# A change to a kernel

A Trainium2 kernel in raw Bass. Each change is traced through the code before it is run; then its result is given, and at the end why.

## The inputs

From the reference program:

~~~python
kernel_name = 'mk_xattn_seq_d4_seqx_r8_bc9e06'
~~~

The reference program's inputs, by name, type and shape:

~~~text
x: float32 [32, 64, 256]
ctx_2048: float32 [32, 64, 256]
mask_1x1xSxS2_fc1: float32 [1, 1, 64, 64]
mask_Bx1xSxS2_ff1: float32 [32, 1, 64, 64]
L0_xattn_w_qk: float32 [64, 64]
L0_xattn_w_v: float32 [64, 64]
L0_xattn_b_v: float32 [64]
L0_xattn_w_t: float32 [64, 64]
L0_xattn_b_t: float32 [64]
L1_xattn_ln1_s: float32 [256]
L1_xattn_ln1_b: float32 [256]
L1_xattn_w_qkv: float32 [256, 768]
L1_xattn_b_qkv: float32 [768]
L1_xattn_w_ao: float32 [256, 256]
L1_xattn_b_ao: float32 [256]
L1_xattn_ln2_s: float32 [256]
L1_xattn_ln2_b: float32 [256]
L1_xattn_w_q: float32 [256, 256]
L1_xattn_b_q: float32 [256]
L1_xattn_w_kv: float32 [256, 512]
L1_xattn_b_kv: float32 [512]
L1_xattn_w_co: float32 [256, 256]
L1_xattn_b_co: float32 [256]
L1_xattn_ln3_s: float32 [256]
L1_xattn_ln3_b: float32 [256]
L1_xattn_w1: float32 [256, 1024]
L1_xattn_b1: float32 [1024]
L1_xattn_w2: float32 [1024, 256]
L1_xattn_b2: float32 [256]
L2_xattn_ln1_s: float32 [256]
L2_xattn_ln1_b: float32 [256]
L2_xattn_w_qkv: float32 [256, 768]
L2_xattn_b_qkv: float32 [768]
L2_xattn_w_ao: float32 [256, 256]
L2_xattn_b_ao: float32 [256]
L2_xattn_ln2_s: float32 [256]
L2_xattn_ln2_b: float32 [256]
L2_xattn_w_q: float32 [256, 256]
L2_xattn_b_q: float32 [256]
L2_xattn_w_kv: float32 [256, 512]
L2_xattn_b_kv: float32 [512]
L2_xattn_w_co: float32 [256, 256]
L2_xattn_b_co: float32 [256]
L2_xattn_ln3_s: float32 [256]
L2_xattn_ln3_b: float32 [256]
L2_xattn_w1: float32 [256, 1024]
L2_xattn_b1: float32 [1024]
L2_xattn_w2: float32 [1024, 256]
L2_xattn_b2: float32 [256]
L3_xattn_ln1_w: float32 [256]
L3_xattn_ln1_b: float32 [256]
L3_xattn_ln2_w: float32 [256]
L3_xattn_ln2_b: float32 [256]
L3_xattn_maa_x: float32 [256]
L3_xattn_maa_w1: float32 [256, 160]
L3_xattn_maa_w2: float32 [5, 32, 256]
L3_xattn_maa_stack: float32 [5, 256]
L3_xattn_time_decay: float32 [256]
L3_xattn_decay_w1: float32 [256, 64]
L3_xattn_decay_w2: float32 [64, 256]
L3_xattn_faaaa: float32 [32, 8]
L3_xattn_Wr: float32 [256, 256]
L3_xattn_Wk: float32 [256, 256]
L3_xattn_Wv: float32 [256, 256]
L3_xattn_Wg: float32 [256, 256]
L3_xattn_Wo: float32 [256, 256]
L3_xattn_gn_w: float32 [256]
L3_xattn_gn_b: float32 [256]
L3_xattn_ffn_maa_k: float32 [256]
L3_xattn_ffn_maa_r: float32 [256]
L3_xattn_ffn_Wk: float32 [256, 256]
L3_xattn_ffn_Wr: float32 [256, 256]
L3_xattn_ffn_Wv: float32 [256, 256]
~~~

## The kernel

This version passes the check below. Parts that the changes do not touch are left out, as marked.

~~~python
from contextlib import ExitStack
import numpy as np
import concourse.bass as bass
from concourse import mybir
F32 = mybir.dt.float32
ALU = mybir.AluOpType
ACT = mybir.ActivationFunctionType
AX = mybir.AxisListType.X
P = 128
B, S, D = 32, 64, 256
T = B * S
NP = 4
GT = NP * P
GB = GT // S
# ... lines 15 to 29 left out
NMAA, RMAA, RDEC = 5, 32, 64
SETS = {"first": 3, "middle": 3, "last": 4}
# ... lines 32 to 40 left out
WL, WL_SETS, WL_COLS = packed(first=(("qk", 2 * D), ("v", D)), middle=(("ao", D), ("k2", D), ("v2", D), ("q2", D)),
                              last=(("co", D), ("w1", DFF)))
VL, VL_SETS, VL_COLS = packed(first=(("ln1_s", 2), ("ln1_b", 2), ("bq", 4), ("bk", 2)),
                              middle=(("ln2_s", 2), ("ln2_b", 2), ("bq2", 4), ("bk2", 2)),
                              last=(("ln3_s", 2), ("ln3_b", 2), ("b1", NJ)))
RL, RL_SETS, RL_COLS = packed(first=(("bv", D),), middle=(("bao", D), ("bv2", D), ("bco", D)), last=(("b2", D),))
# ... lines 47 to 56 left out
def build(nc, io):
    ctx = ExitStack()
    with ctx:
        def sb(name, *shape):
            return ctx.enter_context(nc.sbuf_tensor(name, [P, *shape], F32))
        ps = ctx.enter_context(nc.psum_tensor("ps", [P, 8, 512], F32))
        x_mid = nc.dram_tensor("x_mid", [T, D], F32, kind="Internal").ap()
        sem = lambda n: ctx.enter_context(nc.semaphore(n))
# ... lines 65 to 70 left out
        area = sb("area", max(sum(map(size, sizes_b.values())), sum(map(size, sizes_c.values()))))
        weights = {"ident": sb("ident", P)}
# ... lines 73 to 104 left out
def phase_a(nc, io, ps, w, x_mid, ld_b, ld_set):
    ctx = ExitStack()
    with ctx:
# ... lines 108 to 123 left out
        t_ps, gate_ok, keep_ok, out_ok = sem("t_ps"), sem("gate_ok"), sem("keep_ok"), sem("out_ok")
# ... lines 125 to 130 left out
        def _(sp):
# ... lines 132 to 140 left out
            with sp.Fori(0, NG - 1) as it:
# ... lines 142 to 145 left out
                sp.wait_ge(out_ok, NP * it + NP)
# ... lines 147 to 149 left out
            sp.wait_ge(out_ok, NP * NG)
# ... lines 151 to 153 left out
        def _(pool):
            pool.dma_start(w["ident"][:, :], io["ident"]).then_inc(ld_b, 16)
# ... lines 156 to 158 left out
            with pool.Fori(0, NG) as it:
                pool.wait_ge(out_free, it + 1)
                for p in range(NP):
                    pool.wait_ge(gate_ok, NP * it + p + 1)
                    pool.tensor_tensor(x_out[:, p, :], x_keep[:, p, :], gate[:, p % 2, :], ALU.add).then_inc(out_ok, 1)
# ... lines 164 to 222 left out
        def _(act):
            act.wait_ge(ld_w, 16 * 3)
            with act.Fori(0, NG) as it:
# ... lines 226 to 230 left out
                def exps(p):
# ... lines 232 to 234 left out
                    for i in range(4):
                        a = act.activation(att[:, p % 2, i, :], ps[:, EN + 2 * (p % 2) + i // 2, (i % 2) * D:(i % 2 + 1) * D],
                                           ACT.Exp, bias=neg_max[:, p, i:i + 1], accum_out=row_sum[:, p, i:i + 1])
                    a.then_inc(exp_ok, 1)
                def relu(p):
                    act.wait_ge(t_ps, NP * it + p + 1)
                    if p >= 2:
                        act.wait_ge(out_ok, NP * it + p - 1)
                    act.activation(gate[:, p % 2, :], ps[:, TPS, 0:D], ACT.Relu, bias=bt[:, 0:1]).then_inc(gate_ok, 1)
# ... lines 244 to 257 left out
        def _(dve):
            dve.wait_ge(ld_w, 16 * 3)
            with dve.Fori(0, NG) as it:
# ... lines 261 to 265 left out
                def values(p):
                    dve.wait_ge(xv_ps, NP * it + p + 1)
                    dve.tensor_tensor(xv_b[:, p % 2, :].rearrange("q (j c) -> q j c", j=2),
                                      ps[:, XV, 0:D].rearrange("q (j c) -> q j c", j=2),
                                      bv[:, :].unsqueeze(1).broadcast_to([P, 2, P]), ALU.add).then_inc(xvb_ok, 1)
# ... lines 271 to 293 left out
                values(0)
                for p in range(NP):
                    row_max(p)
                    scale_values(p)
                    if p + 1 < NP:
                        values(p + 1)
# ... lines 300 to 302 left out
def phase_b(nc, io, ps, w, x_mid, ld_b, ld_c, ld_set):
    ctx = ExitStack()
    with ctx:
# ... lines 306 to 315 left out
        bn, mv, var, rstd, xc = sb("bn", NP, 6), sb("mv", NP, 2), sb("var", NP), sb("rstd", NP), sb("xc", NP, D)
        minus_half, gate_mark = sb("minus_half", NP), sb("gate_mark", 1)
        hT = sb("hT", NC, GT)
        qM = [w["self_q"], sb("cross_q", NC, GB, 2, S)]
# ... lines 320 to 331 left out
        q_ps, q_ok, k_ps, k_low_ok, k_high_ok, v_ps, v_ok = (sems(2, n) for n in ("q_ps", "q_ok", "k_ps", "k_low_ok", "k_high_ok", "v_ps", "v_ok"))
        bn_ok, mv_ok, var_ok, rstd_ok, xc_ok = (sems(2, n) for n in ("bn_ok", "mv_ok", "var_ok", "rstd_ok", "xc_ok"))
        ln_ps, h_ok, bias_ok = sems(3, "ln_ps"), sems(3, "h_ok"), sems(3, "bias_ok")
# ... lines 335 to 338 left out
        m_ps, out_ok = sem("m_ps"), sem("out_ok")
# ... lines 340 to 342 left out
        def weight(n, c, a=0, b=None):
            lo, hi = WL[n]
            return w["wl"][:, c, lo + a:hi if b is None else lo + b]
        def vec(n, i, f=slice(0, P)):
            return w["vl"][f, VL[n][0] + i:VL[n][0] + i + 1]
# ... lines 348 to 351 left out
        def after(engine, semaphore, count):
            if not (isinstance(count, int) and count == 0):
                engine.wait_ge(semaphore, count)
        SC, PT, CX, YB = 0, 2, 4, 6
        CT, OUT = CX, CX + 1
        block = ctx.enter_context(nc.Block())
        @block.sync
        def _(sp):
# ... lines 360 to 364 left out
            def load_mask(n, src):
                sp.wait_ge(cmask_ok, 2 * n)
                for par in range(2):
                    sp.dma_start(raw_mask[par * S:(par + 1) * S, :, :], src).then_inc(ld_mask, 16)
# ... lines 369 to 371 left out
            def store(n, dst):
                sp.wait_ge(out_ok, NP * n + 2 * NP)
# ... lines 374 to 384 left out
            for par in range(2):
                sp.dma_start(raw_mask[par * S:(par + 1) * S, :, :], mask_rows[0]).then_inc(ld_mask, 16)
# ... lines 387 to 398 left out
            sp.wait_ge(q_ok[0], 4 * NG)
            sp.wait_ge(v_ok[0], 2 * NG)
            reload("first")
            load_x(n + 2, rows[0])
            store(n, rows[n])
            mark_ready("first", 1)
# ... lines 405 to 407 left out
            sp.wait_ge(q_ok[1], 4 * NG)
            sp.wait_ge(v_ok[1], 2 * NG)
# ... lines 410 to 430 left out
        def _(pool):
            pool.wait_ge(smask_ok, 2)
            pool.wait_ge(zero_ok, N_ZERO)
            def add_bias(ln, n, p):
                if ln < 2:
                    pool.wait_ge(xc_ok[ln], NP * n + p + 1 if ln == 0 else tile(0, n, p) + 1)
                    x = (x_in, x_cur)[ln]
                    pool.tensor_tensor(x[:, p, :], x[:, p, :], row(("bao", "bco")[ln]), ALU.add).then_inc(bias_ok[ln], 1)
                else:
                    pool.wait_ge(res_ok, tile(1, n, p) + 1)
                    pool.wait_ge(out_ok, NP * n + NP)
                    pool.tensor_tensor(x_mlp[:, p, :], x_cur[:, p, :], row("b2"), ALU.add).then_inc(bias_ok[ln], 1)
# ... lines 443 to 460 left out
            def cross(n, nxt):
# ... lines 462 to 464 left out
                if nxt is not None:
                    pool.wait_ge(ready["middle"], nxt + 1)
                for p in range(NP):
# ... lines 468 to 473 left out
                    if nxt is not None:
                        if p >= 2:
                            add_mask(0, nxt, p - 2)
                        add_bias(0, nxt, p)
                if nxt is None:
# ... lines 479 to 482 left out
            def self_attention(n, last):
                if last is None:
# ... lines 485 to 489 left out
                cubes = ((), (0, 1), (2, 3, 4), (5, 6)) if last is not None else ((),) * NP
                for p in range(NP):
                    if p >= 1:
                        inv_std(0, n, p - 1)
                    elif last is not None:
                        inv_std(1, last, NP - 1)
                    if p + 2 < NP:
                        add_mask(0, n, p + 2)
                    if p == 0 and last is not None:
                        add_bias(2, last, NP - 1)
                    for j in cubes[p][:1]:
                        cube(last, j)
                    if p >= 1:
                        add_bias(1, n, p - 1)
                    for j in cubes[p][1:]:
                        cube(last, j)
                if last is not None:
                    cube(last, NJ - 1)
                inv_std(0, n, NP - 1)
                add_bias(1, n, NP - 1)
            inv_std_first(0)
            self_attention(0, None)
            with pool.Fori(0, TURNS - 1) as it:
                inv_std_first(it + 1)
                cross(it, it + 1)
                self_attention(it + 1, it)
            cross(TURNS - 1, None)
        @block.tensor
# ... lines 518 to 526 stand in the diff
                for b in range(GB // 2):
                    t = (half * GB // 2 + b) * S
                    for odd in range(2):
                        for k in range(NC):
# ... lines 531 to 544 stand in the diff
                    pe.wait_ge(h_ok[0], 2 * n + 2)
                    pe.wait_ge(ready["first"], n + 1)
                project_T("qk", hT, c, q_ps[0])
            def keys_1(n, c):
                pe.wait_ge(q_ok[0], 4 * n + 2 * c + 2)
                project_T("qk", hT, c, k_ps[0], first=D)
            def values_1(n, half):
                pe.wait_ge((k_low_ok, k_high_ok)[half][0], n + 1)
                project_v("v", hT, half, v_ps[0])
            def keys_2(n, c, last):
                if c == 0:
                    pe.wait_ge(ld_enc, 16 * n + 16)
                    pe.wait_ge(ready["middle"], n + 1)
                if last is None:
                    pe.wait_ge(v_ok[0], 2 * n + c + 1)
# ... lines 560 to 578 stand in the diff
                    pe.wait_ge(k_low_ok[a], n + 1)
                    pe.wait_ge(k_high_ok[a], n + 1)
                after(pe, mul_ok, tile(a, n, p))
                for b in range(2):
                    for c in range(NC):
                        mm = pe.matmul(ps[:, SC + b, c * D:(c + 1) * D], qM[a][:, c, 2 * p + b, :, :].rearrange("f h q -> f (h q)"),
                                       kB[a][:, c, 2 * p + b, :, :].rearrange("f r k -> f (r k)"), start=True, stop=True)
                mm.then_inc(sc_ps, 1)
            def probs_T(a, n, p):
                pe.wait_ge(exp_ok, tile(a, n, p) + 1)
                for b in range(2):
                    for i in range(NPP):
                        mm = pe.transpose(ps[:, PT + b, i * P:(i + 1) * P],
                                          sc[:, p % 2, b, 2 * i:2 * i + 2, :].rearrange("q i k -> q (i k)"), w["ident"][:, :])
                    mm.then_inc(pT_ps, 1)
            def times_v(a, n, p):
                if p == 0:
                    pe.wait_ge(v_ok[a], 2 * n + 2)
                pe.wait_ge(pT_ok, 2 * tile(a, n, p) + 2)
                after(pe, c_ok, tile(a, n, p))
                after(pe, res_ok, tile(a, n, p))
                for b in range(2):
                    for i in range(NPP):
                        mm = pe.matmul(ps[:, CX + b, i * 2 * VW:(i + 1) * 2 * VW], pT[:, b, i, :], vP[a][:, 2 * p + b, i, :],
                                       start=True, stop=True)
                mm.then_inc(v_sum_ps, 1)
            def result_T(a, n, p):
                pe.wait_ge(tok_ok, tile(a, n, p) + 1)
                for b in range(2):
                    mm = pe.transpose(ps[:, CT, b * P:(b + 1) * P], c_tok[:, b, :], w["ident"][:, :])
                mm.then_inc(c_ps, 1)
            def out_project(a, n, p):
                if p == 0:
                    pe.wait_ge(ready[("middle", "last")[a]], n + 1)
                pe.wait_ge(c_ok, tile(a, n, p) + 1)
                for par in range(2):
                    mm = pe.matmul(ps[:, OUT, 0:D], cT[:, par, p * P:(p + 1) * P], weight(("ao", "co")[a], par),
                                   start=(par == 0), stop=(par == 1))
                mm.then_inc(o_ps, 1)
            def third_norm_T(n, nxt):
# ... lines 619 to 625 stand in the diff
                    pe.wait_ge(h_ok[2], 2 * n + 2)
                else:
                    pe.wait_ge(sq_ok, NJ * n + j - 1)
                for k in range(NC):
                    mm = pe.matmul(ps[:, YB + j % 2, :], weight("w1", k, j * P, (j + 1) * P), hT[:, k, :],
                                   start=(k == 0), stop=(k == NC - 1))
                mm.then_inc(hid_ps, 1)
            def mlp_out(n, p, nxt):
                if p == 0:
                    pe.wait_ge(g_ok, NJ * n + NJ)
# ... lines 636 to 642 stand in the diff
                mm.then_inc(m_ps, 1)
            def cross(n, nxt):
                beside = nxt is not None
                if beside:
                    first_norm_T(nxt)
                scores(1, n, 0)
                if beside:
                    queries_1(nxt, 0)
                scores(1, n, 1)
                if beside:
                    queries_1(nxt, 1)
                    keys_1(nxt, 0)
                for p in range(NP):
                    probs_T(1, n, p)
                    if p >= 1:
                        out_project(1, n, p - 1)
                    if p + 2 < NP:
                        scores(1, n, p + 2)
                    elif beside and p + 2 == NP:
                        scores(0, nxt, 0)
                    times_v(1, n, p)
                    if beside:
                        if p == 0:
                            keys_1(nxt, 1)
                        elif p + 1 < NP:
                            values_1(nxt, p - 1)
                        else:
                            scores(0, nxt, 1)
                    result_T(1, n, p)
                if not beside:
# ... lines 673 to 675 left out
                    hidden(n, 1)
                    for j in range(2, NJ):
                        hidden(n, j)
                    for p in range(NP):
                        mlp_out(n, p, None)
            def self_attention(n, last):
                beside = last is not None
                if not beside:
                    scores(0, n, 0)
                    scores(0, n, 1)
                for p in range(NP):
                    probs_T(0, n, p)
                    if p >= 1:
                        out_project(0, n, p - 1)
                    elif beside:
                        out_project(1, last, NP - 1)
                    if p + 2 < NP:
                        scores(0, n, p + 2)
                    times_v(0, n, p)
                    if beside:
                        if p == 0:
                            third_norm_T(last, n)
                        else:
                            for j in ((0, 1, 2), (3, 4, 5), (6, 7))[p - 1]:
                                hidden(last, j)
                    result_T(0, n, p)
# ... lines 702 to 713 stand in the diff
            for c in range(2):
                queries_1(0, c)
            for c in range(2):
                keys_1(0, c)
            for half in range(2):
                values_1(0, half)
            self_attention(0, None)
            with pe.Fori(0, TURNS - 1) as it:
                cross(it, it + 1)
                self_attention(it + 1, it)
            cross(TURNS - 1, None)
        @block.scalar
        def _(act):
            act.wait_ge(ld_b, 16 * N_B_CONST)
            act.wait_ge(zero_ok, N_ZERO)
            def norm_out(ln, n):
# ... lines 730 to 741 stand in the diff
                for r in range(NR):
                    f = slice(r * PF, (r + 1) * PF)
                    op = act.activation(kB[a][f, 0, :, r, :], ps[f, YB, :].rearrange("f (b k) -> f b k", k=S), ACT.Identity,
                                        bias=vec(("bk", "bk2")[a], 0, f))
                op.then_inc(k_low_ok[a], 1)
            def exps(a, n, p):
                act.wait_ge(sub_ok, tile(a, n, p) + 1)
                t = sc[:, p % 2, :, :, :].rearrange("q b i k -> q (b i k)")
                act.activation(t, t, ACT.Exp).then_inc(exp_ok, 1)
            def copy_pT(a, n, p):
                for b in range(2):
                    act.wait_ge(pT_ps, 2 * tile(a, n, p) + b + 1)
                    act.activation(pT[:, b, :, :].rearrange("k i q -> k (i q)"), ps[:, PT + b, :], ACT.Copy).then_inc(pT_ok, 1)
            def copy_cT(a, n, p):
                act.wait_ge(c_ps, tile(a, n, p) + 1)
                act.activation(cT[:, :, p * P:(p + 1) * P].rearrange("f h (b q) -> f b h q", b=2),
                               ps[:, CT, 0:D].rearrange("f (b h q) -> f b h q", b=2, h=2), ACT.Copy).then_inc(c_ok, 1)
            def pre_square(n, j):
                act.wait_ge(hid_ps, NJ * n + j + 1)
                if j >= 3:
                    act.wait_ge(g_ok, NJ * n + j - 2)
                act.activation(pre[:, j % 3, :], ps[:, YB + j % 2, :], ACT.Identity, bias=vec("b1", j)).then_inc(pre_ok, 1)
                act.activation(poly[:, j % 3, :], ps[:, YB + j % 2, :], ACT.Square, bias=vec("b1", j)).then_inc(sq_ok, 1)
            def tanh(n, j):
                act.wait_ge(arg_ok, NJ * n + j + 1)
                t = poly[:, j % 3, :]
                act.activation(t, t, ACT.Tanh, scale=GELU_C).then_inc(th_ok, 1)
            def cross(n, nxt):
# ... lines 770 to 779 stand in the diff
                        copy_cT(1, n, p - 1)
                    copy_pT(1, n, p)
                    if p + 1 < NP:
                        exps(1, n, p + 1)
                    elif beside:
                        exps(0, nxt, 0)
                if not beside:
                    copy_cT(1, n, NP - 1)
                    norm_out(2, n)
                    pre_square(n, 0)
                    for j in range(NJ):
                        if j + 1 < NJ:
                            pre_square(n, j + 1)
                        tanh(n, j)
            def self_attention(n, last):
                beside = last is not None
                if not beside:
                    exps(0, n, 0)
                for p in range(NP):
                    if p >= 1:
                        copy_cT(0, n, p - 1)
                    elif beside:
                        copy_cT(1, last, NP - 1)
                    copy_pT(0, n, p)
                    if p + 1 < NP:
                        exps(0, n, p + 1)
# ... lines 806 to 832 left out
                queries(1, n, 0)
                queries(1, n, 1)
            norm_out(0, 0)
            queries(0, 0, 0)
            queries(0, 0, 1)
# ... lines 838 to 844 left out
        def _(dve):
            for a in range(2):
                dve.memset(kB[a][:, :, :, :, :], 0.0).then_inc(zero_ok, 1)
                dve.memset(vP[a][:, :, :, :], 0.0).then_inc(zero_ok, 1)
            dve.wait_ge(zero_ok, 4)
            for a in range(2):
                for odd in range(2):
                    dve.memset(vP[a][odd * S:(odd + 1) * S, :, :, odd * VW + PF:odd * VW + VW], 1.0).then_inc(zero_ok, 1)
            dve.memset(minus_half[:, :], -0.5).then_inc(zero_ok, 1)
            dve.memset(inv_sum[:, :, :], 0.0).then_inc(out_ok, NP)
            dve.wait_ge(zero_ok, N_ZERO)
            dve.wait_ge(ld_b, 16 * N_B_CONST)
            dve.tensor_scalar(self_mul[:, :], w["self_mask"][:, :], HD ** -0.5, None, ALU.mult).then_inc(smask_ok, 1)
            dve.tensor_scalar(self_add[:, :], w["self_mask"][:, :], 10000.0, -10000.0, ALU.mult, ALU.add).then_inc(smask_ok, 1)
            dve.wait_ge(smask_ok, 2)
            def stats(s, count, src, tiles):
                for p in tiles:
                    dve.bn_stats(bn[:, p, :], src[:, p, :]).then_inc(bn_ok[s], 1)
                dve.wait_ge(bn_ok[s], count + tiles[-1] + 1)
                dve.memset(gate_mark[:, :], 0.0)
                for p in tiles:
                    dve.bn_aggr(mv[:, p, :], bn[:, p, :]).then_inc(mv_ok[s], 1)
                for p in tiles:
                    dve.wait_ge(mv_ok[s], count + p + 1)
                    dve.tensor_scalar(var[:, p:p + 1], mv[:, p, 1:2], EPS, None, ALU.add).then_inc(var_ok[s], 1)
            def norm(s, count, src, p):
                dve.wait_ge(rstd_ok[s], count + p + 1)
                dve.tensor_scalar(xc[:, p, :], src[:, p, :], mv[:, p, 0:1], rstd[:, p:p + 1], ALU.subtract, ALU.mult).then_inc(xc_ok[s], 1)
# ... lines 873 to 878 stand in the diff
                dve.wait_ge(k_ps[a], 2 * n + 2)
                for r in range(NR):
                    f = slice(r * PF, (r + 1) * PF)
                    op = dve.tensor_scalar(kB[a][f, 1, :, r, :], ps[f, YB + 1, :].rearrange("f (b k) -> f b k", k=S),
                                           vec(("bk", "bk2")[a], 1, f), None, ALU.add)
                op.then_inc(k_high_ok[a], 1)
            def values(a, n, half):
                dve.wait_ge(v_ps[a], 2 * n + half + 1)
                for odd in range(2):
                    h = slice(odd * S, (odd + 1) * S)
                    r = row(("bv", "bv2")[a])[h, odd * P:(odd + 1) * P]
                    op = dve.tensor_tensor(vP[a][h, 4 * half:4 * half + 4, :, odd * VW:odd * VW + PF],
                                           ps[h, YB + half, :].rearrange("k (b i e) -> k b i e", b=4, e=PF),
                                           r.rearrange("k (i e) -> k i e", e=PF).unsqueeze(1).broadcast_to([S, 4, NPP, PF]), ALU.add)
                op.then_inc(v_ok[a], 1)
            def cross_masks(n):
                dve.wait_ge(ld_mask, 32 * n + 32)
                dve.tensor_scalar(cross_mul[:, :, :], raw_mask[:, :, :], HD ** -0.5, None, ALU.mult).then_inc(cmask_ok, 1)
                dve.tensor_scalar(cross_add[:, :, :], raw_mask[:, :, :], 10000.0, -10000.0, ALU.mult, ALU.add).then_inc(cmask_ok, 1)
                dve.wait_ge(cmask_ok, 2 * n + 2)
            def mask(a, n, p):
                dve.wait_ge(sc_ps, tile(a, n, p) + 1)
                if a == 0:
                    dve.tensor_tensor(sc[:, p % 2, :, :, :].rearrange("q b i k -> q (b i) k"),
                                      ps[:, SC:SC + 2, :].rearrange("q b (i k) -> q (b i) k", k=S),
# ... lines 904 to 908 left out
            def subtract_max(a, n, p):
                dve.wait_ge(add_ok, tile(a, n, p) + 1)
                t = sc[:, p % 2, :, :, :].rearrange("q b i k -> q (b i) k")
                dve.tensor_reduce(neg_max[:, p % 2, :], t, AX, ALU.max, negate=True).then_inc(max_ok, 1)
                dve.wait_ge(max_ok, tile(a, n, p) + 1)
                dve.tensor_tensor(t, t, neg_max[:, p % 2, :].unsqueeze(2).broadcast_to([P, 2 * NPAIR, S]), ALU.add).then_inc(sub_ok, 1)
            def normalize(a, n, p):
                dve.wait_ge(v_sum_ps, tile(a, n, p) + 1)
                pairs = ps[:, CX:CX + 2, 0:NPAIR * VW].rearrange("q b (i v) -> q b i v", v=VW)
                dve.reciprocal(inv_sum[:, :, :], pairs[:, :, :, PF:VW].rearrange("q b i v -> q b (i v)")).then_inc(inv_ok, 1)
                dve.wait_ge(inv_ok, tile(a, n, p) + 1)
                for par in range(2):
                    h = slice(par * S, (par + 1) * S)
                    op = dve.tensor_tensor(c_tok[h, :, :].rearrange("q b (i d) -> q b i d", d=HD),
                                           pairs[h, :, :, par * HD:(par + 1) * HD],
                                           inv_sum[h, :, :].unsqueeze(3).broadcast_to([S, 2, NPAIR, HD]), ALU.mult)
                op.then_inc(tok_ok, 1)
            def residual(a, n, p):
                dve.wait_ge(o_ps, tile(a, n, p) + 1)
                dve.wait_ge(bias_ok[a], NP * n + p + 1)
                if a == 0 and not isinstance(n, int):
# ... lines 930 to 933 left out
            def behind(a, n, p):
                norm(1, tile(a, n, 0), x_cur, p)
            def cubic(n, j):
                dve.wait_ge(sq_ok, NJ * n + j + 1)
                t = poly[:, j % 3, :]
                dve.tensor_scalar(t, t, 0.044715, 1.0, ALU.mult, ALU.add).then_inc(poly_ok, 1)
            def gelu(n, j):
                dve.wait_ge(th_ok, NJ * n + j + 1)
                dve.scalar_tensor_tensor(act_g[:, j, :], poly[:, j % 3, :], 1.0, pre[:, j % 3, :], ALU.add, ALU.mult).then_inc(g_ok, 1)
            def result(n, p):
                if p == 0:
                    dve.wait_ge(out_free, n + 1)
                dve.wait_ge(m_ps, NP * n + p + 1)
                dve.wait_ge(bias_ok[2], NP * n + p + 1)
                dve.scalar_tensor_tensor(x_out[:, p, :], ps[:, YB + p % 2, 0:D], 0.5, x_mlp[:, p, :], ALU.mult, ALU.add).then_inc(out_ok, 1)
            def cross(n, nxt):
                beside = nxt is not None
                if beside:
                    first_norm(nxt)
                mask(1, n, 0)
                mask(1, n, 1)
                subtract_max(1, n, 0)
                subtract_max(1, n, 1)
                if beside:
                    dve.wait_ge(ready["first"], nxt + 1)
                for p in range(NP):
                    if p >= 1:
                        residual(1, n, p - 1)
                    if p + 2 < NP:
# ... lines 963 to 982 stand in the diff
                    cubic(n, 0)
                    for j in range(NJ):
                        if j + 1 < NJ:
                            cubic(n, j + 1)
                        gelu(n, j)
                    for p in range(NP):
                        result(n, p)
            def self_attention(n, last):
                beside = last is not None
                if not beside:
                    mask(0, n, 0)
                    mask(0, n, 1)
                    subtract_max(0, n, 0)
                    subtract_max(0, n, 1)
                for p in range(NP):
                    if p >= 1:
# ... lines 999 to 1004 stand in the diff
                        cubic(last, 2)
                    if beside and p == 3:
                        gelu(last, 3)
                        cubic(last, 5)
                    if p >= 1:
                        behind(0, n, p - 1)
                    elif beside:
                        behind(1, last, NP - 1)
# ... lines 1013 to 1024 stand in the diff
                            gelu(last, 1)
                            cubic(last, 3)
                            gelu(last, 2)
                            cubic(last, 4)
                        elif p == 3:
                            gelu(last, 4)
                            cubic(last, 6)
                            gelu(last, 5)
                if beside:
                    cubic(last, 7)
                    gelu(last, 6)
                residual(0, n, NP - 1)
                dve.wait_ge(ready["middle"], n + 1)
                keys_high(1, n)
# ... lines 1039 to 1049 stand in the diff
            values(0, 0, 0)
            values(0, 0, 1)
            self_attention(0, None)
            with dve.Fori(0, TURNS - 1) as it:
                cross(it, it + 1)
                self_attention(it + 1, it)
            cross(TURNS - 1, None)
def phase_c(nc, io, ps, w, x_mid, ld_c):
    ctx = ExitStack()
    with ctx:
        def sb(name, *shape):
            return ctx.enter_context(nc.sbuf_tensor("c_" + name, [P, *shape], F32))
        def sem(name):
            return ctx.enter_context(nc.semaphore("c_" + name))
        NS = NC * RS
        ORDER = (1, 0, 2, 3, 4)
        OUTS = 11
        PROJ_DONE = (1, 5, 7, 9, 11)
        x_in, x_cur, x_out = sb("x_in", NP, D), sb("x_cur", NP, D), sb("x_out", NP, D)
        s0, prev = sb("s0", NS, GB), sb("prev", 2, NC, GB)
        bn, mv, var, rstd, xc = sb("bn", NP, 6), sb("mv", NP, 2), sb("var", NP), sb("rstd", NP), sb("xc", NP, D)
        gate_mark = sb("gate_mark", 1)
        minus_half, eps = sb("minus_half", NP), sb("eps", 1)
        xn = [sb(f"xn{n}", NC, GB, S + 1) for n in (1, 2)]
        sx, xx = sb("sx", NC, GT), sb("xx", NC, GT)
        maa = sb("maa", 2, GT)
# ... lines 1076 to 1088 left out
        bn_ok, mv_ok, var_ok, rstd_ok, xc_ok, ln_ps, xn_ok = (sem(n) for n in ("bn_ok", "mv_ok", "var_ok", "rstd_ok", "xc_ok", "ln_ps", "xn_ok"))
        state_ok, sx_ok, xx_ok, maa_ps, maa_ok = (sem(n) for n in ("state_ok", "sx_ok", "xx_ok", "maa_ps", "maa_ok"))
        mix_ps, mix_ok, x5_ok, proj_ps = (sem(n) for n in ("mix_ps", "mix_ok", "x5_ok", "proj_ps"))
        dec_ok, dexp_ok, decay_ok, k_ok, v_ok, r_ok, th_ok, gg_ok = (sem(n) for n in ("dec_ok", "dexp_ok", "decay_ok", "k_ok", "v_ok", "r_ok", "th_ok", "gg_ok"))
        ruk_ok, ruk_ps, vb_ps, kv_ok, st_ok, rs_ok, red_ps, bonus_ok, att_ok = (sem(n) for n in ("ruk_ok", "ruk_ps", "vb_ps", "kv_ok", "st_ok", "rs_ok", "red_ps", "bonus_ok", "att_ok"))
        mean_ps, dm_ok, sqr_ok, var_ps, gvar_ok, grstd_ok, nrm_ok, gn_ok, o_ok = (sem(n) for n in ("mean_ps", "dm_ok", "sqr_ok", "var_ps", "gvar_ok", "grstd_ok", "nrm_ok", "gn_ok", "o_ok"))
        o_ps, res_ok, ff_in_ok, kk_ps, relu_ok, kk_ok, rr_ps, rr_ok, ff_ps, ff_ok, out_ok = (sem(n) for n in ("o_ps", "res_ok", "ff_in_ok", "kk_ps", "relu_ok", "kk_ok", "rr_ps", "rr_ok", "ff_ps", "ff_ok", "out_ok"))
        rows = x_mid.rearrange("(g p q) d -> g q p d", p=NP, q=P)
        out_rows = io["out"].rearrange("(g p q) d -> g q p d", p=NP, q=P)
        def weight(n, c, a=0, b=None):
            lo, hi = WC[n]
            return w["wc"][:, c, lo + a:hi if b is None else lo + b]
        def vec(n, c):
            return w["vc"][:, VC[n] + c:VC[n] + c + 1]
# ... lines 1103 to 1108 left out
        def _(sp):
            def store(it):
                sp.wait_ge(out_ok, NP * it + NP)
# ... lines 1112 to 1129 left out
        def _(pool):
            pool.wait_ge(const_ok, 3)
            with pool.Fori(0, NG) as it:
                def inv_std(ln, tiles):
                    pool.wait_ge(var_ok, 2 * NP * it + ln * NP + tiles.stop)
# ... lines 1135 to 1149 left out
        def _(pe):
            pe.wait_ge(ld_c, 16 * N_C_CONST)
            with pe.Fori(0, NG) as it:
                def norm_T(ln):
                    for p in range(NP):
                        pe.wait_ge(xc_ok, 2 * NP * it + ln * NP + p + 1)
                        for c in range(NC):
                            mm = pe.transpose(ps[:, LN + c, p * P:(p + 1) * P], xc[:, p, c * P:(c + 1) * P], w["ident"][:, :])
                    mm.then_inc(ln_ps, 1)
                def mix(n):
                    i = ORDER[n]
                    src, first = (w["maa2a"], RMAA * i) if i < 4 else (w["maa2b"], 0)
                    f = slice(first, first + RMAA)
# ... lines 1163 to 1167 left out
                def bank_free(m):
# ... lines 1169 to 1175 left out
                    else:
                        pe.wait_ge((k_ok, v_ok, r_ok)[(old - 3) // 2], NC * it + (old - 3) % 2 + 1)
                def project(n, name, m0):
                    pe.wait_ge(x5_ok, NMAA * NC * it + n * NC + NC)
                    for c in range(NC):
                        bank_free(m0 + c)
                        for k in range(NC):
                            mm = pe.matmul(ps[:, PROJ + (m0 + c) % 4, :], weight(name, k, c * P, (c + 1) * P), x5[:, n % 2, k, :],
                                           start=(k == 0), stop=(k == NC - 1))
                        mm.then_inc(proj_ps, 1)
                norm_T(0)
                pe.wait_ge(xx_ok, NC * it + NC)
                for i, (rows_, bank) in enumerate(((P, MAA), (RMAA, MAA + 1))):
                    for k in range(NC):
                        mm = pe.matmul(ps[0:rows_, bank, :], weight("maa1", k, i * P, i * P + rows_), xx[:, k, :],
# ... lines 1191 to 1196 left out
                for k in range(NC):
                    mm = pe.matmul(ps[0:RDEC, PROJ, :], weight("dec1", k), x5[:, 0, k, :], start=(k == 0), stop=(k == NC - 1))
# ... lines 1199 to 1218 left out
                pe.wait_ge(v_ok, NC * it + NC)
# ... lines 1220 to 1237 left out
                for p in range(NP):
                    if p >= 2:
                        pe.wait_ge(res_ok, NP * it + p - 1)
                    for k in range(NC):
                        mm = pe.matmul(ps[:, OUT + p % 2, 0:D], oT[:, k, p * P:(p + 1) * P], weight("o", k), start=(k == 0), stop=(k == NC - 1))
                    mm.then_inc(o_ps, 1)
                norm_T(1)
                pe.wait_ge(ff_in_ok, 2 * NC * it + 2 * NC)
                for c in range(NC):
                    for k in range(NC):
                        mm = pe.matmul(ps[:, KK + c, :], weight("fk", k, c * P, (c + 1) * P), x5[:, 0, k, :], start=(k == 0), stop=(k == NC - 1))
                    mm.then_inc(kk_ps, 1)
                for p in range(NP):
                    if p >= 2:
                        pe.wait_ge(rr_ok, NP * it + p - 1)
                    for k in range(NC):
                        mm = pe.matmul(ps[:, RR + p % 2, 0:D], x5[:, 1, k, p * P:(p + 1) * P], weight("fr", k), start=(k == 0), stop=(k == NC - 1))
                    mm.then_inc(rr_ps, 1)
                pe.wait_ge(kk_ok, NC * it + NC)
                for p in range(NP):
                    if p >= 2:
                        pe.wait_ge(ff_ok, NP * it + p - 1)
                    for k in range(NC):
                        mm = pe.matmul(ps[:, FF + p % 2, 0:D], kk[:, k, p * P:(p + 1) * P], weight("fv", k), start=(k == 0), stop=(k == NC - 1))
                    mm.then_inc(ff_ps, 1)
        @block.scalar
        def _(act):
            act.wait_ge(ld_c, 16 * N_C_CONST)
            act.wait_ge(const_ok, 3)
            with act.Fori(0, NG) as it:
                def norm_out(ln, scale, bias):
                    act.wait_ge(ln_ps, 2 * it + ln + 1)
                    for c in range(NC):
                        act.activation(xn[ln][:, c, :, 1:S + 1], seqs(ps[:, LN + c, :]), ACT.Identity, bias=vec(bias, c), scale=vec(scale, c)).then_inc(xn_ok, 1)
# ... lines 1272 to 1281 left out
                for c in range(NC):
                    act.wait_ge(proj_ps, OUTS * it + 2 + c)
                    act.activation(dexp[:, c, :], ps[:, PROJ + 1 + c, :], ACT.Exp, bias=vec("decay", c)).then_inc(dexp_ok, 1)
# ... lines 1285 to 1287 left out
                for dst, ok, m in ((kF, k_ok, 3), (vF, v_ok, 5), (rF, r_ok, 7)):
# ... lines 1289 to 1297 left out
                for c in range(NC):
                    act.wait_ge(var_ps, NC * it + c + 1)
                    act.activation(gn_var[:, c, :], ps[:, VAR + c, :], ACT.Ln, bias=eps[:, 0:1]).then_inc(gvar_ok, 1)
# ... lines 1301 to 1303 left out
                for c in range(NC):
                    act.wait_ge(nrm_ok, NC * it + c + 1)
                    act.activation(nrm[:, c, :], nrm[:, c, :], ACT.Identity, bias=vec("gn_b", c), scale=vec("gn_w", c)).then_inc(gn_ok, 1)
# ... lines 1307 to 1317 left out
        def _(dve):
# ... lines 1319 to 1323 left out
            with dve.Fori(0, NG) as it:
                def stats(ln, src, tiles):
                    n = 2 * NP * it + ln * NP
# ... lines 1327 to 1335 left out
                def norm(ln, src, tiles):
                    for p in tiles:
                        dve.wait_ge(rstd_ok, 2 * NP * it + ln * NP + p + 1)
                        dve.tensor_scalar(xc[:, p, :], src[:, p, :], mv[:, p, 0:1], rstd[:, p:p + 1], ALU.subtract, ALU.mult).then_inc(xc_ok, 1)
                def shift(ln):
                    dve.wait_ge(xn_ok, 2 * NC * it + (ln + 1) * NC)
                    if ln == 0:
                        dve.wait_ge(state_ok, 3 * it + 2)
                    for c in range(NC):
                        dve.tensor_tensor(seqs(sx[:, c, :]), xn[ln][:, c, :, 0:S], xn[ln][:, c, :, 1:S + 1], ALU.subtract).then_inc(sx_ok, 1)
# ... lines 1346 to 1349 left out
                for c in range(NC):
                    dve.wait_ge(sx_ok, 2 * NC * it + c + 1)
                    dve.scalar_tensor_tensor(seqs(xx[:, c, :]), seqs(sx[:, c, :]), vec("maa_x", c), xn[0][:, c, :, 1:S + 1], ALU.mult, ALU.add).then_inc(xx_ok, 1)
                for n in range(NMAA):
                    if n >= 2:
                        dve.wait_ge(proj_ps, OUTS * it + PROJ_DONE[n - 2])
                    for c in range(NC):
                        m = n * NC + c
                        dve.wait_ge(mix_ps, NMAA * NC * it + m + 1)
                        dve.scalar_tensor_tensor(x5[:, n % 2, c, :], ps[:, MIX + m % 4, :], vec(f"st{ORDER[n]}", c), sx[:, c, :], ALU.add, ALU.mult).then_inc(mix_ok, 1)
                for c in range(NC):
                    dve.wait_ge(r_ok, NC * it + c + 1)
                    dve.wait_ge(k_ok, NC * it + c + 1)
                    dve.scalar_tensor_tensor(ruk[:, c, :], rF[:, c, :], vec("u", c), kF[:, c, :], ALU.mult, ALU.mult).then_inc(ruk_ok, 1)
# ... lines 1364 to 1409 left out
                for i, mixer in enumerate(("fmk", "fmr")):
                    for c in range(NC):
                        dve.wait_ge(sx_ok, 2 * NC * it + NC + c + 1)
                        dve.scalar_tensor_tensor(seqs(x5[:, i, c, :]), seqs(sx[:, c, :]), vec(mixer, c), xn[1][:, c, :, 1:S + 1], ALU.mult, ALU.add).then_inc(ff_in_ok, 1)
                dve.wait_ge(out_free, it + 1)
                for p in range(NP):
# ... lines 1416 to 1419 left out
                    dve.scalar_tensor_tensor(x_out[:, p, :], ff[:, p % 2, :], 0.5, x_cur[:, p, :], ALU.mult, ALU.add).then_inc(out_ok, 1)
def kernel(**inputs):
# ... lines 1422 to 1448 left out
    def head_chunks(v):
        out = np.zeros((P, 2 * NC), f4)
        for c in range(NC):
            for par, rows in enumerate((even_head, ~even_head)):
                out[rows, 2 * c + par] = chunks(v)[rows, c]
# ... lines 1454 to 1477 left out
    lay["ident"] = (i == j)
# ... lines 1479 to 1493 left out
~~~

## The check

Each version is built for the chip and then run in the instruction-level simulator with its race detector on. The run must end, and the outputs must be finite and agree with the reference within bounds. A version can fail by a data race, a semaphore race, a deadlock, NaN or inf, wrong values, a read of memory that it has not written, or a refusal by the build. The simulator fills memory that was never written with NaN and refuses most reads of bytes that still belong to an earlier tile. The race detector takes semaphore waits and drains, with what follows from them, as order. Queue order serves between TensorE's matmuls and transposes, except in the row-tile case below; on another engine it does not order a compute instruction's write after an earlier compute instruction's read, whatever the distance. It also counts as data races, when nothing orders them, two engines on one PSUM bank and 32-partition quadrant, reads included; two matmuls from different row tiles of one tiling mode into one bank and quadrant; and two Pool instructions in which different Q7 cores both read or both write the same 16 partitions, the cores being counted from each operand's start partition. A wait on an engine's compute instruction covers its earlier compute instructions. Most reads of SBUF or PSUM bytes last written under another tensor's name are refused, padding included.

## Change 1, to the kernel above

~~~diff
--- before.py
+++ after.py
@@ -518,9 +518,9 @@
         def _(pe):
             pe.wait_ge(ld_b, 16 * N_B_CONST)
             pe.wait_ge(zero_ok, N_ZERO)
-            def project_T(name, rhs, c, done, first=0):
+            def project_T(name, rhs, c, done, first=0, bank=YB):
                 for k in range(NC):
-                    mm = pe.matmul(ps[:, YB + c, :], weight(name, k, first + c * P, first + (c + 1) * P), rhs[:, k, :],
+                    mm = pe.matmul(ps[:, bank + c, :], weight(name, k, first + c * P, first + (c + 1) * P), rhs[:, k, :],
                                    start=(k == 0), stop=(k == NC - 1))
                 mm.then_inc(done, 1)
             def project_v(name, lhs, half, done):
@@ -531,14 +531,17 @@
                             mm = pe.matmul(ps[odd * S:(odd + 1) * S, YB + half, b * P:(b + 1) * P], lhs[:, k, t:t + S],
                                            weight(name, k, odd * P, (odd + 1) * P), start=(k == 0), stop=(k == NC - 1))
                 mm.then_inc(done, 1)
+            NORM_BANK = (YB, CX, YB)
             def norm_T(ln, n):
                 for p in range(NP):
                     pe.wait_ge(xc_ok[min(ln, 1)], (NP * n if ln == 0 else tile(ln - 1, n, 0)) + p + 1)
                     for c in range(NC):
-                        mm = pe.transpose(ps[:, YB + c, p * P:(p + 1) * P], xc[:, p, c * P:(c + 1) * P], w["ident"][:, :])
+                        mm = pe.transpose(ps[:, NORM_BANK[ln] + c, p * P:(p + 1) * P], xc[:, p, c * P:(c + 1) * P], w["ident"][:, :])
                 mm.then_inc(ln_ps[ln], 1)
             def first_norm_T(n):
-                after(pe, q_ok[1], 4 * n)
+                if not isinstance(n, int):
+                    pe.wait_ge(out_ok, NP * n)
+                after(pe, v_ok[1], 2 * n)
                 norm_T(0, n)
             def queries_1(n, c):
                 if c == 0:
@@ -560,19 +563,12 @@
                 else:
                     pe.wait_ge(sq_ok, NJ * last + NJ - 1 + c)
                 project_T("k2", enc, c, k_ps[1])
-            def second_norm_T(n, last):
-                if last is None:
-                    pe.wait_ge(k_low_ok[1], n + 1)
-                    pe.wait_ge(k_high_ok[1], n + 1)
-                else:
-                    pe.wait_ge(out_ok, NP * last + 2 * NP)
-                norm_T(1, n)
             def values_2(n, half):
-                pe.wait_ge(h_ok[1], 2 * n + 2)
+                pe.wait_ge((k_low_ok, k_high_ok)[half][1], n + 1)
                 project_v("v2", enc, half, v_ps[1])
             def queries_2(n, c):
-                pe.wait_ge(v_ok[1], 2 * n + c + 1)
-                project_T("q2", hT, c, q_ps[1])
+                pe.wait_ge(h_ok[1], 2 * n + 2)
+                project_T("q2", hT, c, q_ps[1], bank=PT)
             def scores(a, n, p):
                 if p == 0:
                     pe.wait_ge(q_ok[a], 4 * n + 4)
@@ -619,7 +615,7 @@
                 if nxt is not None:
                     pe.wait_ge(v_ok[0], 2 * nxt + 2)
                 else:
-                    pe.wait_ge(q_ok[1], 4 * n + 4)
+                    pe.wait_ge(out_ok, NP * n + NP)
                 norm_T(2, n)
             def hidden(n, j):
                 if j < 2:
@@ -636,7 +632,7 @@
                 if p >= 2:
                     pe.wait_ge(out_ok, NP * n + NP + p - 1)
                 elif nxt is not None:
-                    pe.wait_ge((k_low_ok, k_high_ok)[p][1], nxt + 1)
+                    pe.wait_ge(v_ok[1], 2 * nxt + p + 1)
                 for j in range(NJ):
                     mm = pe.matmul(ps[:, YB + p % 2, 0:D], act_g[:, j, p * P:(p + 1) * P], w["w2"][:, j, :],
                                    start=(j == 0), stop=(j == NJ - 1))
@@ -702,12 +698,15 @@
                 keys_2(n, 0, last)
                 out_project(0, n, NP - 1)
                 keys_2(n, 1, last)
-                if beside:
-                    for p in range(NP):
-                        mlp_out(last, p, n)
-                second_norm_T(n, last)
                 values_2(n, 0)
                 values_2(n, 1)
+                if beside:
+                    mlp_out(last, 0, n)
+                    mlp_out(last, 1, n)
+                norm_T(1, n)
+                if beside:
+                    mlp_out(last, 2, n)
+                    mlp_out(last, 3, n)
                 queries_2(n, 0)
                 queries_2(n, 1)
             first_norm_T(0)
@@ -730,12 +729,12 @@
                 act.wait_ge(ready[("first", "middle", "last")[ln]], n + 1)
                 act.wait_ge(ln_ps[ln], n + 1)
                 for c in range(NC):
-                    act.activation(hT[:, c, :], ps[:, YB + c, :], ACT.Identity, bias=vec(f"ln{ln + 1}_b", c),
+                    act.activation(hT[:, c, :], ps[:, (YB, CX, YB)[ln] + c, :], ACT.Identity, bias=vec(f"ln{ln + 1}_b", c),
                                    scale=vec(f"ln{ln + 1}_s", c)).then_inc(h_ok[ln], 1)
             def queries(a, n, c):
                 act.wait_ge(q_ps[a], 2 * n + c + 1)
                 for par in range(2):
-                    act.activation(qM[a][:, c, :, par, :], ps[:, YB + c, :].rearrange("f (b q) -> f b q", q=S), ACT.Identity,
+                    act.activation(qM[a][:, c, :, par, :], ps[:, (YB, PT)[a] + c, :].rearrange("f (b q) -> f b q", q=S), ACT.Identity,
                                    bias=vec(("bq", "bq2")[a], 2 * c + par), scale=w["parity"][:, par:par + 1]).then_inc(q_ok[a], 1)
             def keys_low(a, n):
                 act.wait_ge(k_ps[a], 2 * n + 1)
@@ -770,10 +769,10 @@
                 beside = nxt is not None
                 if beside:
                     norm_out(0, nxt)
+                    queries(0, nxt, 0)
+                    queries(0, nxt, 1)
                 exps(1, n, 0)
                 if beside:
-                    queries(0, nxt, 0)
-                    queries(0, nxt, 1)
                     keys_low(0, nxt)
                 for p in range(NP):
                     if p >= 1:
@@ -873,6 +872,8 @@
             def first_norm(n):
                 dve.wait_ge(ld_x, 16 * n + 16)
                 stats(0, NP * n, x_in, range(NP))
+                if not isinstance(n, int):
+                    dve.wait_ge(ln_ps[1], n)
                 for p in range(NP):
                     norm(0, NP * n, x_in, p)
             def keys_high(a, n):
@@ -963,20 +964,21 @@
                         mask(1, n, p + 2)
                     elif beside and p + 2 == NP:
                         mask(0, nxt, 0)
+                    if p >= 1:
+                        behind(1, n, p - 1)
+                    normalize(1, n, p)
                     if beside:
                         if p == 0:
                             keys_high(0, nxt)
                         elif p + 1 < NP:
                             values(0, nxt, p - 1)
-                    if p >= 1:
-                        behind(1, n, p - 1)
-                    normalize(1, n, p)
                     if p + 2 < NP:
                         subtract_max(1, n, p + 2)
                     elif beside:
-                        if p + 1 == NP:
+                        if p + 2 == NP:
+                            subtract_max(0, nxt, 0)
+                        else:
                             mask(0, nxt, 1)
-                        subtract_max(0, nxt, p + 2 - NP)
                 if not beside:
                     residual(1, n, NP - 1)
                     behind(1, n, NP - 1)
@@ -999,6 +1001,7 @@
                         residual(0, n, p - 1)
                     elif beside:
                         residual(1, last, NP - 1)
+                        subtract_max(0, n, 1)
                     if p + 2 < NP:
                         mask(0, n, p + 2)
                     if beside and p == 2:
@@ -1013,12 +1016,11 @@
                     normalize(0, n, p)
                     if p == 0:
                         cross_masks(n)
-                    if beside and p == 1:
-                        cubic(last, 0)
                     if p + 2 < NP:
                         subtract_max(0, n, p + 2)
                     if beside:
                         if p == 1:
+                            cubic(last, 0)
                             cubic(last, 1)
                             gelu(last, 0)
                         elif p == 2:
@@ -1039,11 +1041,11 @@
                 if beside:
                     gelu(last, 7)
                 behind(0, n, NP - 1)
+                values(1, n, 0)
+                values(1, n, 1)
                 if beside:
                     for p in range(NP):
                         result(last, p)
-                values(1, n, 0)
-                values(1, n, 1)
             dve.wait_ge(ready["first"], 1)
             first_norm(0)
             keys_high(0, 0)
~~~

### Trace

**Step 1. The hunks, in order.**
- PE `project_T` gains `bank=YB`. Banks are SC=0,1; PT=2,3; CX=4,5 (CT=4, OUT=5); YB=6,7.
- `norm_T` writes `NORM_BANK[ln] + c`, so the second norm moves to banks 4,5. `first_norm_T` waits `out_ok` NP*n and `v_ok[1]` 2n instead of `q_ok[1]`.
- `second_norm_T` is removed. `values_2` waits `k_low_ok`/`k_high_ok`. `queries_2` waits `h_ok[1]` and writes banks 2,3.
- `third_norm_T` without `nxt` waits `out_ok`. `mlp_out` p<2 waits `v_ok[1]`.
- PE tail order becomes keys, values_2, mlp 0,1, norm_T(1), mlp 2,3, queries_2.
- ACT: the read banks follow; `queries(0, nxt, *)` moves ahead of `exps(1, n, 0)`.
- DVE: `first_norm` waits `ln_ps[1]` n before writing xc; in cross, keys/values follow normalize; `subtract_max(0, nxt, 0)` moves to p=2 and `subtract_max(0, n, 1)` to self p=0; `cubic(last, 0)` shifts; `values(1, n, *)` go before `result`.

**Step 2. Banks 4,5 under norm_T(1).** The last earlier users are `normalize(0,n,3)` (reads 4,5), `copy_cT(0,n,3)` (reads 4) and `residual(0,n,3)` (reads 5). Does the first transpose wait for that residual? Its own wait is only for xc of tile 0. `values_2(n, 1)` stands before it and waits `k_high_ok[1]` n+1. DVE issues `keys_high(1, n)` after `residual(0, n, NP - 1)`, and a wait covers earlier DVE work. Bank 4 closes by the `c_ok` wait in `out_project(0, n, 3)`, and normalize by `tok_ok` in `result_T`. After it, ACT reads 4,5 in norm_out(1). The next PE write there is `times_v(1,n,0)`, behind the `h_ok[1]` 2n+2 wait of `queries_2`.

**Step 3. Banks 2,3 under queries_2.** `copy_pT(0,n,3)` reads them; `times_v(0,n,3)` already waited `pT_ok`. ACT `queries(1,n,c)` then reads PT+c. The next writer `probs_T(1,n,0)` follows `scores(1,n,0)`, which waits `q_ok` 4n+4. No overlap. Each projection is 512 fp32, one bank.

**Step 4. Banks 6,7.** Self turn n with last: `keys_2` waits sq_ok 8·last+7 and 8·last+8, hidden tiles 6 and 7. `values_2(n,0)` waits k_low (bank 6 read), `values_2(n,1)` waits k_high (bank 7 read). `mlp_out` 0 and 1 wait `v_ok[1]` 2n+1 and 2n+2, the DVE reads of 6 and 7. `mlp_out` 2 and 3 wait results 0 and 1 by `out_ok` NP·last+NP+1 and +2.

**Step 5. first_norm_T after the tail.** At cross(it, it+1) it waits out_ok 4(it+1). The memset gives 4, and self_attention(it, it-1) brings the sum to 4+4·it. For it=0 that is 4, met at the start; nothing was stored to bank 6,7 but values, and `v_ok[1]` 2 covers them. For it=1 the target 8 needs all four results of turn 0. n=0 as an int skips both. The final third_norm_T asks 4·(TURNS-1)+4, exactly the total after the last self turn, and DVE values precede those results.

**Step 6. xc.** `behind(0,n,p)` fills xc for norm_T(1,n). Formerly `values(1,...)` on DVE waited behind h_ok[1], which ordered the next `first_norm`. That chain is gone, most clearly at n=0 with no results. Is xc overwritten while PE reads? `dve.wait_ge(ln_ps[1], n)` with n=it+1 needs norm_T(1,it) finished, which closes it. For the first call n is an int and nothing has been read.

**Step 7. mv and bn across the same lost chain.** `stats(0,...)` stands ahead of the new wait and rewrites mv, while `behind(0,0,3)` may still be reading `mv[:, 3, 0:1]`; DVE queue order does not order that write after the read. However, stats first does `dve.wait_ge(bn_ok[s], count + tiles[-1] + 1)`, a wait on DVE instructions issued after behind, so it covers behind. bn's old readers were closed by the `mv_ok` waits. Pool's rewrite of rstd follows var_ok, later on DVE still. `var` was read by Pool before rstd_ok, which behind waited for.

**Step 8. hT.** norm_out(1) writes hT after ln_ps[1]; the hidden reads are earlier in PE order. norm_out(0,nxt) waits ln_ps[0], after queries_2 in PE order. qM[0] is rewritten after q_ps[0], behind the old scores(0).

**Step 9. The moved subtract_max.** At cross p=2 DVE runs residual(1,n,1), mask(0,nxt,0), behind, normalize, values(0,nxt,1), subtract_max(0,nxt,0). The last needs Pool's `add_mask(0, nxt, 0)`, at Pool's p=2, which needs the mask just made. Tile 1 is masked at p=3, added by Pool at p=3 and subtracted in self p=0; counts of max_ok and sub_ok stay in tile order. neg_max[:,1] was last read by the subtraction of (1,n,3) at cross p=1, and mask(0,nxt,1) at p=3, covered through add_ok, is later. For (0,n,3) the mask at self p=1 follows the subtraction of tile 1 at p=0. ACT takes exps(0,n,1) after copy_pT(0,n,0).

**Step 10. A cycle?** Self p=0: residual(1,last,3) needs out_project(1,last,3), after probs_T(0,n,0), which needs exps(0,n,0), whose sub_ok came in cross. Cross start: ACT's queries(0,nxt,1) needs PE past scores(1,n,1), which needs mul_ok of mask(1,n,0); DVE reaches that without exps. values(0,nxt,1) at DVE p=2 needs values_1(nxt,1), issued after times_v(1,n,2), which needs residual(1,n,1), already issued. Tail: values(1,n,0) needs values_2, which needs keys_high and keys_low; mlp_out(0) needs gelu 7, issued before behind. results need mlp_out, and mlp_out 2 needs result 0, reached because norm_T(1) waits only for behind. Self p=1: subtract_max(0,n,3) needs Pool's add_mask(0,n,3), ahead of cube 0 in Pool's order, so moving cubic(0) blocks nothing.

**Step 11. Weight reload and the unseen.** q_ok[1] no longer implies the DVE values are done in turn 0. The printed SP lines wait both `q_ok[1]` and `v_ok[1]`. ACT's tail is partly left out (806 to 832), as are SP's load waits; no verdict is drawn from them.

**Step 12. Weighing.** No printed line leaves an access open. The riskiest is the transposes into OUT's bank 5 against `residual(0,n,3)`, closed by the `k_high_ok[1]` wait in `values_2(n, 1)`; next is xc, closed by the `ln_ps[1]` wait. The forecast is that the version passes.

Verdict before the run: it passes the check (chance of passing: 85 in 100).

### Result

The version passed the check.

## Why change 1 passed

A near version failed with a data race:

~~~text
RaceCondition: Single-core race (core 0)
WRITE(b_xc) without proper synchronization with prior op READ(b_xc) which is PE instruction #453, but this WRITE is only synchronized with PE instructions through #452.
Prior Instruction I-1104 :  PE Matmult wait:S[b_xc_ok2]>=1 out=[dt.float32@ps_set+2048:[[4096, 128], [1, 128]]] in=[dt.float32@ident_set:[[128, 128], [1, 128]], dt.float32@b_xc_set:[[1024, 128], [1, 128]]] start_tensor_calc=True stop_tensor_calc=True is_transpose=True tile_size=(128, 128) tile_position=(0, 0) 
[cut]
~~~

From that version to this one:

~~~diff
--- before.py
+++ after.py
@@ -873,4 +873,6 @@
                 dve.wait_ge(ld_x, 16 * n + 16)
                 stats(0, NP * n, x_in, range(NP))
+                if not isinstance(n, int):
+                    dve.wait_ge(ln_ps[1], n)
                 for p in range(NP):
                     norm(0, NP * n, x_in, p)
~~~

The place most easily broken is `xc` between turn 0 and turn 1. PE's `norm_T(1, 0)` transposes it, then DVE's `first_norm` for turn 1 overwrites it. In the kernel before the change, `values_2` waited `h_ok[1]`. DVE's `values(1, ...)` waits `v_ps[1]`, so it came after those transposes.

Now `values_2` and the DVE `values` stand ahead of `norm_T(1, n)`, and that chain is gone. In later turns `result(last, 3)` waits for `mlp_out(last, 3, n)`, which PE issues after `norm_T(1, n)`. Turn 0 has no results, so only the added `dve.wait_ge(ln_ps[1], n)` orders it: n=1 needs the last transpose of turn 0.

The near version lacks that line. Its message names the prior read, PE #453: a transpose waiting `b_xc_ok2` >= 1, reading `b_xc` from offset 0 and writing `ps` at 2048. Taken as elements, 2048 / 512 is bank 4, so this is the first transpose of `norm_T(1, 0)`. DVE was ordered only through #452, likely the last matmul of `values_2(0, 1)`. The printed part of the message names the written buffer, `b_xc`, but not the writing instruction; it is likely `norm(0, ...)` of turn 1.

The deciding rule is the check's: a write needs a semaphore order after another engine's read. The code supplies it.

On a chip. No chip run of this version is shown, and a pass in the simulator leaves that open.

The trace in hindsight. The forecast was right. Step 6 decided it: it found the lost chain, singled out n=0 as having no results, and closed it with `ln_ps[1]`. The near run confirms that hazard, although step 12 ranked it second to bank 5.

Step 5 is false in "nothing was stored to bank 6,7 but values". In turn 0 `keys_2` also writes banks 6 and 7. Their readers are closed by the `k_low_ok[1]` and `k_high_ok[1]` waits in `values_2`, so the conclusion stands.

Step 1 is false in that `subtract_max(0, nxt, 0)` moves to p=2. The old call `subtract_max(0, nxt, p + 2 - NP)` already ran tile 0 at p=2; only tile 1 moved, from p=3 to self p=0. The order that step 9 traces is right.

The pass settles under the checker the doubts over banks 2 to 5, `mv` and a cycle. Step 11 left ACT's tail and SP's load waits open, since those lines are left out.

To carry over. When work on one engine is moved ahead of another engine's read of a shared buffer, check whether its wait was what ordered the next overwrite of that buffer. Check the first trip separately, where the work that orders later trips may not exist.
